# A change to a kernel

A Trainium2 kernel in raw Bass. Each change is traced through the code before it is run; then its result is given, and at the end why.

## The inputs

From the reference program:

~~~python
kernel_name = 'mk_flamingo_gated_d2_seqx_r4_cf8d42'
~~~

The reference program's inputs, by name, type and shape:

~~~text
x: float32 [16, 112, 256]
ctx_1024: float32 [16, 375, 256]
mask_BxS2_bk0: bool [16, 375]
g_xattn: float32 [2]
g_ffn: float32 [2]
L0_xattn_kv_gate: float32 []
L0_xattn_gamma_media: float32 [256]
L0_xattn_beta_media: float32 [256]
L0_xattn_gamma_lat: float32 [256]
L0_xattn_beta_lat: float32 [256]
L0_xattn_Wq: float32 [256, 512]
L0_xattn_Wk: float32 [256, 512]
L0_xattn_Wv: float32 [256, 512]
L0_xattn_Wout: float32 [512, 256]
L0_ffn_gate_w: float32 [8, 256]
L0_ffn_w1: float32 [8, 512, 256]
L0_ffn_w2: float32 [8, 256, 512]
L0_ffn_w3: float32 [8, 512, 256]
L1_xattn_g1: float32 [256]
L1_xattn_b1: float32 [256]
L1_xattn_g2: float32 [256]
L1_xattn_b2: float32 [256]
L1_xattn_Wq: float32 [256, 1024]
L1_xattn_Wkv: float32 [256, 2048]
L1_xattn_Wout: float32 [1024, 256]
L1_ffn_w1: float32 [1024, 256]
L1_ffn_conv_w: float32 [1024, 1, 3]
L1_ffn_conv_b: float32 [1024]
L1_ffn_w2: float32 [256, 1024]
~~~

## The kernel

This version passes the check below. Parts that the changes do not touch are left out, as marked.

~~~python
from contextlib import ExitStack
import concourse.bass as bass
from concourse import mybir
F32 = mybir.dt.float32
F16 = mybir.dt.float16
BF16 = mybir.dt.bfloat16
U8 = mybir.dt.uint8
I32 = mybir.dt.int32
ALU = mybir.AluOpType
ACT = mybir.ActivationFunctionType
AX = mybir.AxisListType
NSEQ, TOK, DIM = 16, 112, 256
CTX = 375
CT, CP = 3, 125
KEYS = TOK + CTX
KW = 488
KB = 2
HD = 64
EXPERTS, EB = 8, 4
FB = 8
CHUNK = 512
WSCALE = 64.0
# ... lines 23 to 35 left out
V_GAMMA, V_BETA, V_GLAT, V_BLAT = 0, 2, 4, 6
V_CONVW, V_CONVB = 16, 16 + 3 * FB
NVEC = V_CONVB + FB
V_GATED = NVEC
A_STEPS = 4 * NSEQ
PAIRS = A_STEPS + 8 * NSEQ
FIRST_STEP, LAST_STEP = -9, PAIRS + 21
PT_BUFS = 5
BATCHES = ((0, 6), (6, 16))
TILES = tuple((2 * TOK * (b - a) + EXPERTS * 127) // 128 for a, b in BATCHES)
SCATTERS = (3, 4)
XR_SLOTS = 10
def is_pair(j):
    return 0 <= j < PAIRS
# ... lines 50 to 55 left out
def start_b(n):
    return A_STEPS + 8 * n
def batch_of(n):
    return 0 if n < BATCHES[0][1] else 1
def routed(b):
    return 4 * (BATCHES[b][1] - 1) + 10
def scatters(b):
    n0, n1 = BATCHES[b]
    return [(n, k) for n in range(n0, n1) for k in range(2)]
def first_tile_step(b):
    return routed(b) + 4 + -(-len(scatters(b)) // SCATTERS[b])
def tile(b, i):
    return i + (TILES[0] if b else 0)
def micro(j):
    found = [None, None, None]
    for b in range(2):
        i = j - first_tile_step(b)
        if 0 <= i < TILES[b]:
            found[0], found[2] = ("up", b, i, 0), ("up", b, i, 1)
# ... lines 75 to 124 stand in the diff
FFN_SUM_STEP, FFN_STEP = 26, 32
L1_STEP = 41
# ... lines 127 to 131 left out
X0_TASKS = ("m_gate", "route", "wsum")
def ordinals():
    x0, x1 = [], []
    for j in range(FIRST_STEP, LAST_STEP + 1):
        if is_pair(j + 2):
            x0.append(("q", j + 2))
        for t in early(j):
            (x0 if t[0] in X0_TASKS else x1).append(t)
        found = micro(j)
        x0 += [m[:3] for m in found[:2] if m and m[0] == "down"]
        for t in late(j):
# ... lines 143 to 148 stand in the diff
            return stack.enter_context(nc.sbuf_tensor(name, shape, dt))
        def ps(name):
            return stack.enter_context(nc.psum_tensor(name, [128, 512], F32))
# ... lines 152 to 158 left out
        xs = [dram(f"moe_rows_{b}", (128 * TILES[b], 2 * DIM), F16) for b in range(2)]
        ys = [dram(f"moe_results_{b}", (128 * TILES[b], DIM), F32) for b in range(2)]
# ... lines 161 to 174 left out
        before = sb("earlier_token", [128, 128], F16)
# ... lines 176 to 191 left out
        kT = sb("keys", [128, 2, 2, KW], F16)
        vN = sb("values", [128, 2, 2, 4, 128], F16)
# ... lines 194 to 204 left out
        ctxb = sb("context", [128, 2, CT, DIM])
# ... lines 206 to 211 left out
        bn = sb("bn_stats", [128, 7, 6])
# ... lines 213 to 227 left out
        rt = {name: spare[0][0:TOK, each8 * i:each8 * (i + 1)].rearrange("p (n e) -> p n e", e=EXPERTS)
              for i, name in enumerate(("one1", "one2", "keep1", "keep2", "exp1", "exp2", "t1", "t2"))}
# ... lines 230 to 232 left out
        cmp_ = spare[0][:, 720:720 + max(TILES) * EXPERTS].rearrange("p (t e) -> p t e", e=EXPERTS)
        tex = spare[0][:, 960:960 + max(TILES)]
        late0, late1 = raw[:, 0], raw[:, 1]
        ctx_flat = ctxb[:].rearrange("p a t d -> p (a t d)")
# ... lines 237 to 243 left out
        xnf = late1[0:TOK, 0:DIM]
        xqh = late1[0:TOK, 256:256 + DIM // 2].bitcast(F16)
# ... lines 246 to 253 stand in the diff
        vectors_loaded = sem("vectors_loaded")
        gates_ready, gates_scaled = sem("gates_ready"), sem("gates_scaled")
# ... lines 256 to 275 left out
        k_ready, k_hi, k_split = sem("k_ready"), sem("k_hi"), sem("k_split")
        v_ready, v_hi, v_split = sem("v_ready"), sem("v_hi"), sem("v_split")
# ... lines 278 to 290 left out
        up_ready, tanh_ready, gated, act_split = (
            sem("up_ready"), sem("tanh_ready"), sem("gated"), sem("act_split"))
# ... lines 293 to 299 left out
        def w(chunk, part, col, n):
            at = (2 * chunk + part) * CHUNK + col
            return W[:, at:at + n]
        def expert_half(c, part):
            e, i = c // MOE_CHUNKS, c % MOE_CHUNKS
            if i < 4:
                return eup[:, e % 2, (2 * i + part) * CHUNK:(2 * i + part + 1) * CHUNK]
            return edown[:, e % 2, (2 * i - 8 + part) * CHUNK:(2 * i - 7 + part) * CHUNK]
        def expert_raw(c):
            e, i = c // MOE_CHUNKS, c % MOE_CHUNKS
# ... lines 310 to 315 stand in the diff
            half = (j - A_STEPS) // 4 % 2
            return L1_Q + half, L1_K + half, L1_V + half, 2
# ... lines 318 to 324 left out
        STEPS = range(FIRST_STEP, LAST_STEP + 8)
        @block.sync
        def _(sp):
            sp.dma_start(ctxb[0:CP, 0], ctx_in[0].rearrange("(t p) d -> p t d", p=CP)).then_inc(ctx_loaded[0], 16)
# ... lines 329 to 346 left out
            def load_expert(b, i, part):
# ... lines 348 to 357 left out
                else:
                    if t >= 2:
                        sp.wait_ge(x0_filled, X0_AT[("down",) + ((b, i - 2) if i >= 2 else (0, TILES[0] - 2 + i))])
                    sp.dma_start(edown[:, t % 2], down_dram[e]).then_inc(down_loaded[t % 2], 16)
            def store_result(b, i):
                t = tile(b, i)
                sp.wait_ge(x0_drained, X0_AT[("down", b, i)])
                sp.dma_start(ys[b][128 * i:128 * i + 128, :], yo[:, t % 2]).then_inc(y_stored[t % 2], 16)
# ... lines 366 to 374 left out
            for j in STEPS:
# ... lines 376 to 380 left out
                for b in range(2):
                    i = j - first_tile_step(b)
# ... lines 383 to 387 left out
                    if 0 <= i + 1 < TILES[b]:
                        load_rows(b, i + 1)
                    if 2 <= i + 1 < TILES[b]:
# ... lines 391 to 405 stand in the diff
            pool.memset(idf[:], 0.0)
            pool.memset(idh[:], 0.0)
# ... lines 408 to 412 left out
            pool.memset(growth[:, 0:CT], 1.0)
            pool.memset(growth[:, CT:CT + 1], 1.0 + LN_EPS)
            pool.memset(bias[:, 0:CT], LN_EPS)
            pool.memset(bias[:, CT:CT + 1], LN_EPS * LN_EPS)
# ... lines 417 to 420 left out
            pool.iota(tile_no[:], pattern=[[1, max(TILES)]], base=0, channel_multiplier=0,
# ... lines 422 to 437 left out
            def rstd(stage, n, cols):
                m, r = mv[stage], rs[stage]
                pool.wait_ge(stats_ready[stage], n + 1)
                after(pool.tensor_tensor(r[:, 0:cols], m[:, 0:cols, 1], growth[:, 0:cols], ALU.mult))
                after(pool.tensor_tensor(r[:, 0:cols], r[:, 0:cols], bias[:, 0:cols], ALU.add))
                pool.tensor_tensor(r[:, 0:cols], r[:, 0:cols], minus_half[:, 0:cols], ALU.pow)\
                    .then_inc(rstd_ready[stage], 1)
            def split_context(n, kb, layer):
                pool.wait_ge(x1_drained, X1_AT[("p_turn", n, kb)])
# ... lines 447 to 456 left out
            def split_latents(layer, n):
# ... lines 458 to 465 left out
                for i, (_, _, c) in enumerate(places):
                    for kb in range(KB):
                        scale, shift = latent_vec(c, kb)
# ... lines 469 to 492 left out
            def split_hidden(b, i, half):
# ... lines 494 to 496 left out
                if t >= 2:
                    pool.wait_ge(x0_filled, X0_AT[("down",) + ((b, i - 2) if i >= 2 else (0, TILES[0] - 2 + i))])
                pool.wait_ge(gated, h + 1)
                after(pool.tensor_copy(aT[:, t % 2, 0, 2 * half:2 * half + 2], f))
                pool.tensor_tensor(aT[:, t % 2, 1, 2 * half:2 * half + 2], f,
                                   aT[:, t % 2, 0, 2 * half:2 * half + 2], ALU.subtract).then_inc(act_split, 1)
# ... lines 503 to 510 left out
            def gather(n):
# ... lines 512 to 514 left out
                if n == BATCHES[b][0]:
                    last = tile(b, TILES[b] - 1)
# ... lines 517 to 520 left out
                for k in range(2):
                    pool.indirect_dma_start(
                        yg[:, k], None, ys[b],
# ... lines 524 to 537 stand in the diff
                        split_row(t[1])
                m = micro(j - 1)[2]
                if m:
# ... lines 541 to 547 stand in the diff
                        split_latents(1, t[1])
                if is_pair(j):
                    split_probs(2 * j)
                m = micro(j)[0]
# ... lines 552 to 555 left out
                if is_pair(j):
# ... lines 557 to 559 left out
                for b in range(2):
                    first = SCATTERS[b] * (j - routed(b) - 3)
# ... lines 562 to 568 stand in the diff
            def load_raw(r, at, n, src, col):
                act_e.dma_start(raw[:, at, 0:n * CHUNK], src[:, col * CHUNK:(col + n) * CHUNK])\
                    .then_inc(raw_loaded[at], 16)
# ... lines 572 to 574 left out
            act_e.activation(tgate[:], gates[:, 0:4], ACT.Tanh).then_inc(gates_ready, 1)
            def load_context(n):
                if n >= 2:
                    act_e.wait_ge(x1_filled, X1_AT[("p_turn", n - 2, 1)])
                act_e.dma_start(ctxb[0:CP, n % 2], ctx_in[n].rearrange("(t p) d -> p t d", p=CP))\
                    .then_inc(ctx_loaded[n % 2], 16)
            def spill_context(n):
                act_e.wait_ge(ctx_lo[1], 2 * n + 2)
                act_e.dma_start(kv_dram[n], kv[1][:, n % 2, :, :, TOK:KEYS]).then_inc(spilled[n % 2], 16)
# ... lines 584 to 616 left out
            def round_chunk(c):
                if c % 4 == 0:
                    act_e.wait_ge(raw_loaded[c // 4], 16)
                act_e.activation(w(c, 0, 0, CHUNK), raw4(c), ACT.Copy, scale=WSCALE).then_inc(l0_hi, 1)
            def round_expert(c):
# ... lines 622 to 626 left out
                act_e.activation(expert_half(c, 0), expert_raw(c), ACT.Copy, scale=WSCALE).then_inc(ex_hi, 1)
            def round_l1_chunk(c):
                if c % 4 == 0:
                    act_e.wait_ge(raw_loaded[c // 4 % 2], 16 * (7 + c // 8))
                act_e.activation(w(L0_CHUNKS + c, 0, 0, CHUNK), raw4(c), ACT.Copy, scale=WSCALE).then_inc(l1_hi, 1)
            def exp(u):
# ... lines 633 to 636 left out
                act_e.activation(S[:, u % 4, 0:KEYS], S[:, u % 4, 0:KEYS], ACT.Exp,
                                 bias=rmin[:, u % 4:u % 4 + 1], scale=-1.0,
                                 accum_out=rsum[:, g % 2, u % 8:u % 8 + 1])
            def round_probs(u):
                if u >= 4:
                    act_e.wait_ge(turned[(u - 4) % PT_BUFS], turns_done(u - 4))
                act_e.activation(PR[:, u % 4, 0, 0:KEYS], S[:, u % 4, 0:KEYS], ACT.Copy).then_inc(probs_ready, 1)
            def round_q(j):
# ... lines 645 to 647 left out
                act_e.activation(qT[:, j % 2, 0, :], bX0[:, 0:TOK], ACT.Copy, scale=-0.125 / WSCALE)\
                    .then_inc(q_hi, 1)
            def round_k(j):
# ... lines 651 to 669 stand in the diff
                if t >= 2:
                    act_e.wait_ge(y_stored[t % 2], 16 * (t // 2))
                act_e.activation(yo[:, t % 2], bX0[:, 0:DIM], ACT.Copy).then_inc(x0_drained, 1)
            def part(task):
                name, n = task[0], task[1]
                if name == "p_turn":
                    kb = task[2]
                    act_e.wait_ge(x1_drained, X1_AT[task])
                    if n >= 2:
                        act_e.wait_ge(spilled[n % 2], 16 * (n // 2))
                    act_e.activation(kv[1][:, n % 2, kb, 0, TOK:KEYS], rawT[:, kb], ACT.Identity,
                                     scale=vec[:, 8 + kb + V_GAMMA:9 + kb + V_GAMMA],
                                     bias=vec[:, 8 + kb + V_BETA:9 + kb + V_BETA]).then_inc(ctx_hi[1], 1)
                elif name == "b_lat":
                    act_e.wait_ge(x1_drained, X1_AT[task])
                    if n >= 2:
                        act_e.wait_ge(v_ready, start_b(n - 1))
                    for kb in range(KB):
                        scale, shift = latent_vec(8 + V_GLAT, kb)
                        last = act_e.activation(kv[1][:, n % 2, kb, 0, 0:TOK], latT[:, kb], ACT.Identity,
                                                scale=scale, bias=shift)
                    last.then_inc(lat_hi[1], 1)
                elif name == "o_turn":
                    act_e.wait_ge(x1_filled, X1_AT[task])
                    act_e.activation(oT[:, 0], bX1[:, 0:4 * TOK].rearrange("p (m t) -> p m t", m=4),
                                     ACT.Copy).then_inc(o_hi, 1)
                elif name == "m_turn":
                    slot = n % XR_SLOTS
                    act_e.wait_ge(m_normed, n + 1)
                    if n == XR_SLOTS - 1:
                        act_e.wait_ge(rows_zeroed, 32)
                    if n >= XR_SLOTS:
                        act_e.wait_ge(scattered[0], 16 * len(scatters(0)))
                    act_e.activation(xr[0:TOK, slot, 0:DIM], xnm[:], ACT.Copy).then_inc(row_hi, 1)
                elif name == "f_up":
                    conv(n, task[2])
            def round_context(n):
                if n >= 2:
                    act_e.wait_ge(v_ready, 4 * (n - 1))
                for kb in range(KB):
                    act_e.wait_ge(x1_drained, X1_AT[("p_turn", n, kb)])
                    act_e.activation(kv[0][:, n % 2, kb, 0, TOK:KEYS], rawT[:, kb], ACT.Identity,
                                     scale=vec[:, kb + V_GAMMA:kb + V_GAMMA + 1],
                                     bias=vec[:, kb + V_BETA:kb + V_BETA + 1]).then_inc(ctx_hi[0], 1)
            def round_latents(n):
                act_e.wait_ge(x1_drained, X1_AT[("p_lat", n)])
                if n == 0:
                    act_e.wait_ge(gates_scaled, 1)
                for dst, c in ((latq[:, n % 2], V_GLAT), (kv[0][:, n % 2, :, :, 0:TOK], V_GATED)):
                    for kb in range(KB):
                        scale, shift = latent_vec(c, kb)
                        last = act_e.activation(dst[:, kb, 0], latT[:, kb], ACT.Identity, scale=scale, bias=shift)
                last.then_inc(lat_hi[0], 1)
            def conv(n, j):
                act_e.wait_ge(x1_drained, X1_AT[("f_up", n, j)])
                for i in range(4):
                    b = 4 * j + i
                    last = act_e.activation(hacts[n % 2][:, b, :], hpads[j][:, i, 0:TOK], ACT.Identity,
                                            scale=vec[:, V_CONVW + b:V_CONVW + b + 1],
                                            bias=vec[:, V_CONVB + b:V_CONVB + b + 1])
                last.then_inc(conv_begun, 1)
            def conv_tanh(n, j):
                act_e.wait_ge(conv_done, 2 * n + j + 1)
                act_e.activation(hpads[j][:, :, 1:TOK + 1], hacts[n % 2][:, 4 * j:4 * j + 4, :], ACT.Tanh, scale=0.5)\
                    .then_inc(ffn_tanh, 1)
            act_e.wait_ge(zeros_set, 1)
# ... lines 736 to 752 stand in the diff
                if is_pair(j):
                    exp(2 * j)
# ... lines 755 to 783 stand in the diff
                    round_l1_chunk(c)
                for b in range(2):
                    if j == routed(b) + 2:
                        act_e.wait_ge(route_shifted, b + 1)
                        nb = BATCHES[b][1] - BATCHES[b][0]
# ... lines 789 to 798 stand in the diff
                pe.wait_ge(scores_masked, 2 * j)
                for n, (a, b) in enumerate(PASSES):
                    for h in range(2):
                        r = slice(HD * h, HD * h + HD)
                        last = pe.matmul(bS[h][0:TOK, 0:KW], qT[r, j % 2, a, :], kT[r, j % 2, b, :],
# ... lines 804 to 806 left out
            def proj_q(j):
# ... lines 808 to 811 left out
                for kb in range(KB):
                    for a, b in PASSES:
                        rhs = latq[:, n % 2, kb, b, :] if layer == 0 else kv[1][:, n % 2, kb, b, 0:TOK]
                        last = pe.matmul(bX0[:, 0:TOK], w(wq + kb * step, a, 128 * (j % 4), 128), rhs,
                                         start=i == 0, stop=i == 5)
                        i += 1
                last.then_inc(x0_filled, 1)
# ... lines 819 to 825 stand in the diff
                        last = pe.matmul(bK[:, 0:KW], w(wk + kb * step, a, 128 * (j % 4), 128),
                                         kv[layer][:, n % 2, kb, b, 0:KW], start=i == 0, stop=i == 5)
                        i += 1
                last.then_inc(k_ready, 1)
# ... lines 830 to 836 stand in the diff
                        for a, b in PASSES:
                            last = pe.matmul(bV[:, 128 * t:128 * t + 128],
# ... lines 839 to 843 left out
            def sum_values(j):
                pe.wait_ge(v_split, j + 1)
                for h in range(2):
# ... lines 847 to 852 left out
                    for t in range(4):
                        for a, b in PASSES:
                            at = TOK * (4 * a + t)
                            last = pe.matmul(bO[:, col:col + HD], PT[u % PT_BUFS][:, at:at + 128],
                                             vN[:, j % 2, b, t, HD * h:HD * h + HD], start=i == 0, stop=i == 11)
                            i += 1
                    last.then_inc(values_summed, 1)
            def up(b, i, half):
                t = tile(b, i)
                h = 2 * t + half
# ... lines 863 to 869 stand in the diff
                    for kb in range(KB):
                        for a, c in PASSES:
                            at = (2 * (2 * mat + kb) + a) * CHUNK + 128 * m
                            last = pe.matmul(bH[:, 128 * q:128 * q + 128], eup[:, t % 2, at:at + 128],
# ... lines 874 to 876 left out
            def down(b, i):
# ... lines 878 to 882 left out
                for m in range(EB):
                    for a, c in PASSES:
                        at = (2 * (m // 2) + c) * CHUNK + DIM * (m % 2)
                        last = pe.matmul(bX0[:, 0:DIM], aT[:, t % 2, a, m, :], edown[:, t % 2, at:at + DIM],
# ... lines 887 to 889 left out
            def expert(m):
                if m and m[0] == "up":
                    up(m[1], m[2], m[3])
                elif m:
                    down(m[1], m[2])
            def part(task):
# ... lines 896 to 934 left out
                elif name == "m_gate":
                    pe.wait_ge(x1_drained, X1_AT[("m_turn", n)])
# ... lines 937 to 989 left out
            for j in STEPS:
# ... lines 991 to 995 left out
                if is_pair(j):
                    scores(j)
                if is_pair(j + 2):
# ... lines 999 to 1001 left out
                    if j + 2 in (4 * n, start_b(n)):
                        pe.wait_ge(kv_ready[layer], n + 1)
                        if layer:
# ... lines 1005 to 1014 stand in the diff
                if is_pair(j - 2):
                    sum_values(j - 2)
                for t in late(j):
                    part(t)
                expert(m[2])
        @block.vector
        def _(dve):
# ... lines 1022 to 1048 left out
            def quantise_ffn_weights(j):
# ... lines 1050 to 1060 left out
                if 0 <= i < 8:
                    chunk, at = raw4(i), i * CHUNK
# ... lines 1063 to 1066 left out
                    dve.tensor_scalar(wffn[:, at:at + CHUNK], chunk, 1.0, None, ALU.min).then_inc(ffn_rounded, 1)
            def mask_scores(u):
# ... lines 1069 to 1072 left out
                dve.tensor_tensor_reduce(out=S[:, u % 4, 0:KEYS], in0=bS[u % 2][0:TOK, 0:KEYS],
                                         in1=mask[:, m, 0:KEYS], scale=1.0, scalar=3.0e38,
                                         op0=ALU.add, op1=ALU.min,
                                         accum_out=rmin[:, u % 4:u % 4 + 1]).then_inc(scores_masked, 1)
            def split_q(j):
                dve.wait_ge(q_hi, j + 1)
                dve.scalar_tensor_tensor(qT[:, j % 2, 1, :], bX0[:, 0:TOK], -0.125 / WSCALE, qT[:, j % 2, 0, :],
# ... lines 1080 to 1090 stand in the diff
                dve.wait_ge(values_summed, 8 * g + 8)
                if g:
                    dve.wait_ge(x1_filled, X1_AT[("o_turn", g - 1)])
                dve.reciprocal(rinv[:], rsum[:, g % 2])
                dve.drain()
                dve.tensor_tensor(wide[:].rearrange("p (h d) -> p h d", h=8),
                                  bO[0:TOK, :].rearrange("p (h d) -> p h d", h=8),
                                  rinv[:].rearrange("p (h o) -> p h o", o=1).to_broadcast([TOK, 8, HD]),
                                  ALU.mult).then_inc(out_normed, 1)
            def stats(stage, n):
                at = 4 + "MBF".index(stage)
# ... lines 1102 to 1113 stand in the diff
                    dve.bn_aggr(mv["P"][0:CP, t, :], bn[0:CP, t, :])
                dve.bn_aggr(mv["P"][0:TOK, CT, :], bn[0:TOK, CT, :]).then_inc(stats_ready["P"], 1)
            def p_apply(n):
                dve.wait_ge(rstd_ready["P"], n + 1)
                r = rs["P"]
                for t in range(CT):
                    last = dve.tensor_scalar(ctxb[0:CP, n % 2, t, :], ctxb[0:CP, n % 2, t, :],
                                             mv["P"][0:CP, t, 0:1], r[0:CP, t:t + 1], ALU.subtract, ALU.mult)
                last.then_inc(ctx_normed, 1)
                if n:
                    dve.wait_ge(x1_filled, X1_AT[("p_lat", n - 1)])
                dve.tensor_scalar(xn[:], X[:, n], mv["P"][0:TOK, CT, 0:1], r[0:TOK, CT:CT + 1],
                                  ALU.subtract, ALU.mult).then_inc(lat_normed, 1)
# ... lines 1127 to 1130 left out
            def m_apply(n):
                if n:
                    dve.wait_ge(x1_filled, X1_AT[("m_turn", n - 1)])
                    dve.wait_ge(row_ready, n)
                apply_x("M", n, xnm[:]).then_inc(m_normed, 1)
            def b_apply(n):
                dve.wait_ge(x1_filled, X1_AT[("b_lat", n - 1) if n else ("p_lat", NSEQ - 1)])
                apply_x("B", n, xn[:]).then_inc(b_normed, 1)
            def combine(n):
                dve.wait_ge(gathered, 32 * (n + 1))
                for k in range(2):
                    last = dve.scalar_tensor_tensor(X[:, n], yg[:, k], R[:, k, n:n + 1], X[:, n],
                                                    ALU.mult, ALU.add)
                    dve.drain()
                dve.memset(rinv[0:1, 0:1], 0.0).then_inc(combined, 1)
                dve.drain()
# ... lines 1147 to 1178 left out
            def place_rows(b):
# ... lines 1180 to 1183 left out
                tiles, first, ends, each = (cnt[:, i] for i in range(4))
# ... lines 1185 to 1219 left out
            def weigh_experts(b):
                n0, n1 = BATCHES[b]
# ... lines 1222 to 1235 left out
                dve.tensor_scalar(R[:, :, n0:n1], rv[:, 0:2, 0:nb], tgs[0:TOK, 2:3], None, ALU.mult)
                dve.drain()
# ... lines 1238 to 1249 stand in the diff
                dve.drain()
                dve.tensor_reduce(fs[:, 0:1], xnf, AX.X, ALU.max, apply_absolute_value=True)
                dve.drain()
                dve.tensor_scalar(fs[:, 0:1], fs[:, 0:1], QMIN_SCALE, None, ALU.max)
                dve.drain()
                dve.reciprocal(fs[:, 1:2], fs[:, 0:1])
                dve.tensor_scalar(fs[:, 2:3], fs[:, 0:1], qfac[0:TOK, 0:1], None, ALU.mult)
# ... lines 1257 to 1262 stand in the diff
            def f_scale(n, j):
                h = hacts[n % 2][:, 4 * j:4 * j + 4, :]
                dve.tensor_tensor(h, h, rate2.rearrange("p (o t) -> p o t", o=1).to_broadcast([128, 4, TOK]), ALU.mult)
                dve.drain()
                dve.tensor_scalar(h, h, ROUND, None, ALU.add)
                dve.drain()
            def f_round(n):
                dve.tensor_scalar(q2T, hacts[n % 2], ROUND, None, ALU.subtract).then_inc(q2_ready, 1)
            def f_act(n, j):
                dve.wait_ge(ffn_tanh, 2 * n + j + 1)
                dve.scalar_tensor_tensor(hacts[n % 2][:, 4 * j:4 * j + 4, :], hpads[j][:, :, 1:TOK + 1], 1.0,
                                         hacts[n % 2][:, 4 * j:4 * j + 4, :], ALU.add, ALU.mult).then_inc(ffn_act, 1)
                dve.drain()
            def f_conv(n, j, tap):
                dve.wait_ge(conv_begun, 2 * n + j + 1)
                if tap == 2:
                    dve.drain()
                for i in range(4):
                    b = 4 * j + i
                    c = V_CONVW + FB * tap + b
                    last = dve.scalar_tensor_tensor(hacts[n % 2][:, b, :], hpads[j][:, i, tap:tap + TOK], vec[:, c:c + 1],
                                                    hacts[n % 2][:, b, :], ALU.mult, ALU.add)
                if tap == 2:
                    last.then_inc(conv_done, 1)
            def part(task):
# ... lines 1288 to 1292 left out
                if name == "p_turn":
# ... lines 1294 to 1297 left out
                    dve.tensor_copy(rawT[:, kb], bX1[:, 0:CTX]).then_inc(x1_drained, 1)
# ... lines 1299 to 1317 left out
                elif name == "m_gate":
                    dve.tensor_copy(LG[:, n], bX0[0:TOK, 0:EXPERTS]).then_inc(x0_drained, 1)
# ... lines 1320 to 1328 left out
                elif name == "f_turn":
                    dve.tensor_copy(xqT, bX1h[:, 0:KB * TOK].rearrange("p (k t) -> p k t", k=KB))
                    dve.tensor_copy(rate, bX1[:, 256:256 + TOK]).then_inc(x1_drained, 1)
# ... lines 1332 to 1340 left out
                elif name == "f_max":
                    j = task[2]
                    dve.tensor_reduce(fs[:, 3 + j:4 + j], bX1[0:TOK, :], AX.X, ALU.max,
# ... lines 1344 to 1352 left out
                elif name == "f_rate":
                    dve.tensor_copy(rate2, bX1[:, 0:TOK]).then_inc(x1_drained, 1)
                    dve.drain()
                elif name == "f_down":
                    dve.scalar_tensor_tensor(X[:, n], bX1[0:TOK, 0:DIM], fs[:, 5:6], X[:, n], ALU.mult, ALU.add)\
                        .then_inc(x1_drained, 1)
# ... lines 1359 to 1408 stand in the diff
                    if j == routed(b) + 2:
# ... lines 1410 to 1424 stand in the diff
           L0_xattn_beta_media, L0_xattn_gamma_lat, L0_xattn_beta_lat, L0_xattn_Wq, L0_xattn_Wk,
           L0_xattn_Wv, L0_xattn_Wout, L0_ffn_gate_w, L0_ffn_w1, L0_ffn_w2, L0_ffn_w3, L1_xattn_g1,
# ... lines 1427 to 1468 left out
~~~

## The check

Each version is built for the chip and then run in the instruction-level simulator with its race detector on. The run must end, and the outputs must be finite and agree with the reference within bounds. A version can fail by a data race, a semaphore race, a deadlock, NaN or inf, wrong values, a read of memory that it has not written, or a refusal by the build. The simulator fills memory that was never written with NaN and refuses most reads of bytes that still belong to an earlier tile.

## Change 1, to the kernel above

~~~diff
--- before.py
+++ after.py
@@ -75,50 +75,53 @@
         if 0 <= i - 1 < TILES[b]:
             found[1] = ("down", b, i - 1)
     return found
+def slack(g):
+    return 0 if g in (BATCHES[0][1] - 1, BATCHES[1][1] - 1) else 1
+def combine_step(n):
+    return start_b(n) - (6 if n in (BATCHES[0][0], BATCHES[1][0]) else 7)
+def p_step(n, first, at):
+    return max(4 * n + at, first)
 def early(j):
     tasks = []
-    if j % 4 == 2 and 0 <= (j - 10) // 4 < NSEQ:
-        tasks.append(("m_gate", (j - 10) // 4))
-    if j % 4 == 1 and 0 <= (j - 9) // 4 < NSEQ:
-        tasks.append(("m_turn", (j - 9) // 4))
-    if j % 4 == 2 and 0 <= (j - 6) // 4 < PAIRS // 4:
-        tasks.append(("o_turn", (j - 6) // 4))
-    if j % 4 == 3 and 0 <= (j - 7) // 4 < PAIRS // 4:
-        tasks.append(("o_proj", (j - 7) // 4))
+    for n in range(NSEQ):
+        if j == 4 * n + 10 + slack(n):
+            tasks.append(("m_gate", n))
+        if j == 4 * n + 9 + slack(n):
+            tasks.append(("m_turn", n))
+    for g in range(PAIRS // 4):
+        if j == 4 * g + 6 + slack(g):
+            tasks.append(("o_turn", g))
+        if j == 4 * g + 7 + slack(g):
+            tasks.append(("o_proj", g))
+    for n in range(NSEQ):
+        if j == start_b(n) + 26:
+            tasks.append(("f_down", n))
     for b in range(2):
         if j == routed(b) + 2:
             tasks.append(("route", b))
     if j == WSUM_STEP:
         tasks.append(("wsum", 0))
-    for n in range(NSEQ):
-        at = j - start_b(n)
-        if at == 16:
-            tasks.append(("f_up", n, 1))
-        if at == 20:
-            tasks.append(("f_max", n, 0))
-        if at == 25:
-            tasks.append(("f_rate", n))
     return tasks
 def late(j):
     tasks = []
-    if j % 4 == 1 and 0 <= (j + 7) // 4 < NSEQ:
-        tasks.append(("p_turn", (j + 7) // 4, 0))
-    if j % 4 == 2 and 0 <= (j + 6) // 4 < NSEQ:
-        tasks.append(("p_turn", (j + 6) // 4, 1))
-    if j % 4 == 3 and 0 <= (j + 5) // 4 < NSEQ:
-        tasks.append(("p_lat", (j + 5) // 4))
     for n in range(NSEQ):
+        if j == 4 * n - 8:
+            tasks.append(("p_turn", n, 0))
+        if j == 4 * n - 7:
+            tasks.append(("p_turn", n, 1))
+        if j == 4 * n - 6:
+            tasks.append(("p_lat", n))
         at = j - start_b(n)
-        if at == -4:
+        if at == -5:
             tasks.append(("b_lat", n))
-        if at == 14:
+        if at == 16:
             tasks.append(("f_turn", n))
-        if at == 15:
-            tasks.append(("f_up", n, 0))
-        if at == 24:
-            tasks.append(("f_max", n, 1))
-        if at == 27:
-            tasks.append(("f_down", n))
+        if at in (17, 18):
+            tasks.append(("f_up", n, at - 17))
+        if at in (20, 21):
+            tasks.append(("f_max", n, at - 20))
+        if at == 22:
+            tasks.append(("f_rate", n))
     return tasks
 EXPERT_STEP = 1
 WSUM_STEP = 31
@@ -143,6 +146,24 @@
             (x0 if t[0] in X0_TASKS else x1).append(t)
     return {t: i + 1 for i, t in enumerate(x0)}, {t: i + 1 for i, t in enumerate(x1)}
 X0_AT, X1_AT = ordinals()
+def with_experts(j):
+    return micro(j)[0] is not None
+RING = 3
+def ring_uses():
+    uses = []
+    for j in range(FIRST_STEP, LAST_STEP + 1):
+        m = micro(j)
+        if is_pair(j + 2):
+            uses.append(("k", j + 2))
+        if m[0]:
+            uses.append(m[0])
+        if is_pair(j):
+            uses.append(("v", j))
+        if m[2]:
+            uses.append(m[2])
+    return uses
+RING_USES = ring_uses()
+RING_AT = {use: i for i, use in enumerate(RING_USES)}
 def build(nc, x_in, ctx_in, mask_in, weights_in, ffn_in, vectors_in, router_in, gates_in, out):
     with ExitStack() as stack:
         def sb(name, shape, dt=F32):
@@ -246,8 +267,8 @@
         xqT = late1[:, 384:384 + TOK].bitcast(F16).rearrange("p (k t) -> p k t", k=KB)
         yg = late1[0:TOK, 512:512 + 2 * DIM].rearrange("p (a d) -> p a d", a=2)
         bS = [ps("bank_scores_0"), ps("bank_scores_1")]
-        bK, bV, bO, bH, bX0, bX1 = (ps(n) for n in (
-            "bank_keys", "bank_values", "bank_out", "bank_hidden", "bank_x0", "bank_x1"))
+        bR = [ps(f"bank_ring_{i}") for i in range(RING)]
+        bO, bX0, bX1 = ps("bank_out"), ps("bank_x0"), ps("bank_x1")
         bX1h = bX1[:].bitcast(F16)
         pool_own = sem("pool_own")
         consts_set, zeros_set = sem("consts_set"), sem("zeros_set")
@@ -310,6 +331,8 @@
             return raw[:, e % 2, i * CHUNK:(i + 1) * CHUNK]
         def raw4(i):
             return raw[:, (i // 4) % 2, (i % 4) * CHUNK:(i % 4 + 1) * CHUNK]
+        def bank(*use):
+            return bR[RING_AT[use] % RING]
         def layer_chunks(j):
             if j < A_STEPS:
                 return L0_Q, L0_K, L0_V, 1
@@ -391,15 +414,17 @@
                         load_expert(b, i + 1, 0)
                     if 2 <= i < TILES[b]:
                         load_expert(b, i, 1)
-                    if 0 <= i - 2 < TILES[b]:
-                        store_result(b, i - 2)
                 for n in range(NSEQ):
-                    if j == start_b(n) + 28:
+                    if j == start_b(n) + 27:
                         sp.wait_ge(out_ready, n + 1)
                         sp.dma_start(out[n], X[:, n]).then_inc(stored, 16)
                 if is_pair(j):
                     for u in (2 * j, 2 * j + 1):
                         turn_probs(u)
+                for b in range(2):
+                    i = j - first_tile_step(b)
+                    if 0 <= i - 1 < TILES[b]:
+                        store_result(b, i - 1)
             sp.wait_ge(stored, 16 * NSEQ)
         @block.gpsimd
         def _(pool):
@@ -524,14 +549,14 @@
                         bass.IndirectOffsetOnAxis(ap=idx[:, k, n:n + 1], axis=0)).then_inc(gathered, 16)
             pool.wait_ge(zeros_set, 1)
             for j in STEPS:
-                if (j + 8) % 4 == 0 and 0 <= (j + 8) // 4 < NSEQ:
-                    rstd("P", (j + 8) // 4, CT + 1)
-                if (j - 8) % 4 == 0 and 0 <= (j - 8) // 4 < NSEQ:
-                    rstd("M", (j - 8) // 4, 1)
                 for n in range(NSEQ):
+                    if j == p_step(n, -8, -10):
+                        rstd("P", n, CT + 1)
+                    if j == 4 * n + 8 + slack(n):
+                        rstd("M", n, 1)
                     if j == start_b(n) - 5:
                         rstd("B", n, 1)
-                    if j == start_b(n) + 12:
+                    if j == start_b(n) + 14:
                         rstd("F", n, 1)
                 for t in early(j - 1):
                     if t[0] == "m_turn":
@@ -541,7 +566,7 @@
                     split_hidden(m[1], m[2], m[3])
                 if (j + 3) % 4 == 0 and 0 <= (j + 3) // 4 < NSEQ:
                     split_latents(0, (j + 3) // 4)
-                for t in late(j - 1):
+                for t in late(j - 2):
                     if t[0] == "p_turn":
                         split_context(t[1], t[2], 1)
                     if t[0] == "b_lat":
@@ -562,7 +587,7 @@
                     for n, k in scatters(b)[max(first, 0):max(first + SCATTERS[b], 0)]:
                         scatter(b, n, k)
                 for n in range(NSEQ):
-                    if j == start_b(n) - 7:
+                    if j == combine_step(n) - 1:
                         gather(n)
         @block.scalar
         def _(act_e):
@@ -651,19 +676,21 @@
                 act_e.wait_ge(k_ready, j + 1)
                 if j >= 2:
                     act_e.wait_ge(scores_ready, 2 * (j - 1))
-                act_e.activation(kT[:, j % 2, 0, :], bK[:, 0:KW], ACT.Copy, scale=1 / WSCALE).then_inc(k_hi, 1)
+                act_e.activation(kT[:, j % 2, 0, :], bank("k", j)[:, 0:KW], ACT.Copy, scale=1 / WSCALE)\
+                    .then_inc(k_hi, 1)
             def round_v(j):
                 act_e.wait_ge(v_ready, j + 1)
                 if j >= 2:
                     act_e.wait_ge(values_summed, 2 * (j - 1))
-                act_e.activation(vN[:, j % 2, 0], bV[:].rearrange("p (t d) -> p t d", t=4), ACT.Copy,
+                act_e.activation(vN[:, j % 2, 0], bank("v", j)[:].rearrange("p (t d) -> p t d", t=4), ACT.Copy,
                                  scale=1 / WSCALE).then_inc(v_hi, 1)
             def round_hidden(b, i, half):
                 h = 2 * tile(b, i) + half
                 act_e.wait_ge(up_ready, h + 1)
                 if h >= 2:
                     act_e.wait_ge(act_split, h - 1)
-                act_e.activation(act[:, h % 2], bH[:, 0:256], ACT.Tanh, scale=0.5 / WSCALE).then_inc(tanh_ready, 1)
+                act_e.activation(act[:, h % 2], bank("up", b, i, half)[:, 0:256], ACT.Tanh, scale=0.5 / WSCALE)\
+                    .then_inc(tanh_ready, 1)
             def copy_result(b, i):
                 t = tile(b, i)
                 act_e.wait_ge(x0_filled, X0_AT[("down", b, i)])
@@ -736,17 +763,19 @@
             for j in STEPS:
                 if j == FIRST_STEP:
                     load_context(1)
-                if (j + 10) % 4 == 0 and 2 <= (j + 10) // 4 < NSEQ:
-                    load_context((j + 10) // 4)
-                if (j + 3) % 4 == 0 and 0 <= (j + 3) // 4 < NSEQ:
-                    spill_context((j + 3) // 4)
+                for n in range(2, NSEQ):
+                    if j == max(4 * n - 14, FIRST_STEP + 1):
+                        load_context(n)
+                if (j + 2) % 4 == 0 and 0 <= (j + 2) // 4 < NSEQ:
+                    spill_context((j + 2) // 4)
                 for n in range(NSEQ):
                     if j == start_b(n) - (6 if n < 2 else 7):
                         reload_context(n)
                 if -9 <= j < -7:
                     for c in range(4 * (j + 9), 4 * (j + 10)):
                         round_chunk(c)
-                if is_pair(j - 1):
+                m = micro(j)
+                if is_pair(j - 1) and not with_experts(j - 1):
                     round_v(j - 1)
                 if is_pair(j + 2):
                     round_q(j + 2)
@@ -755,29 +784,27 @@
                     exp(2 * j + 1)
                 if is_pair(j + 2):
                     round_k(j + 2)
+                if m[0]:
+                    round_hidden(m[0][1], m[0][2], m[0][3])
+                for t in early(j):
+                    part(t)
                 if is_pair(j):
                     act_e.drain()
                     round_probs(2 * j)
                     round_probs(2 * j + 1)
                 load_weights(j)
-                for t in early(j):
+                for t in late(j - 1):
                     part(t)
+                if with_experts(j):
+                    round_v(j)
+                if m[1]:
+                    copy_result(m[1][1], m[1][2])
                 if (j + 4) % 4 == 0 and 0 <= (j + 4) // 4 < NSEQ:
                     round_context((j + 4) // 4)
-                m = micro(j)
-                if m[0]:
-                    round_hidden(m[0][1], m[0][2], m[0][3])
-                if m[1]:
-                    copy_result(m[1][1], m[1][2])
-                for t in late(j):
-                    part(t)
-                if (j + 4) % 4 == 0 and 0 <= (j + 4) // 4 < NSEQ:
                     round_latents((j + 4) // 4)
-                if m[2]:
-                    round_hidden(m[2][1], m[2][2], m[2][3])
                 for n in range(NSEQ):
-                    if j - start_b(n) in (18, 20):
-                        conv_tanh(n, (j - start_b(n) - 18) // 2)
+                    if j - start_b(n) in (19, 20):
+                        conv_tanh(n, j - start_b(n) - 19)
                 for c in expert_chunks(j):
                     round_expert(c)
                 for c in l1_chunk(j):
@@ -789,10 +816,23 @@
                         for i in (1, 2):
                             last = act_e.activation(rt[f"exp{i}"][:, 0:nb], rt[f"exp{i}"][:, 0:nb], ACT.Exp)
                         last.then_inc(route_exp, 1)
+                if m[2]:
+                    round_hidden(m[2][1], m[2][2], m[2][3])
         @block.tensor
         def _(pe):
             pe.wait_ge(consts_set, 1)
             pe.wait_ge(zeros_set, 1)
+            def ring_free(*use):
+                i = RING_AT[use] - RING
+                if i < 0:
+                    return
+                last = RING_USES[i]
+                if last[0] == "k":
+                    pe.wait_ge(k_split, last[1] + 1)
+                elif last[0] == "v":
+                    pe.wait_ge(v_split, last[1] + 1)
+                else:
+                    pe.wait_ge(gated, 2 * tile(last[1], last[2]) + last[3] + 1)
             def scores(j):
                 pe.wait_ge(x0_drained, X0_AT[("q", j)])
                 pe.wait_ge(k_split, j + 1)
@@ -819,7 +859,8 @@
             def proj_k(j):
                 layer, n = layer_of(j), seq_of(j)
                 _, wk, _, step = layer_chunks(j)
-                pe.wait_ge(k_split, j)
+                ring_free("k", j)
+                bK = bank("k", j)
                 i = 0
                 for kb in range(KB):
                     for a, b in PASSES:
@@ -830,7 +871,8 @@
             def proj_v(j):
                 layer, n = layer_of(j), seq_of(j)
                 _, _, wv, step = layer_chunks(j)
-                pe.wait_ge(v_split, j)
+                ring_free("v", j)
+                bV = bank("v", j)
                 for t in range(4):
                     i = 0
                     for kb in range(KB):
@@ -863,7 +905,8 @@
                 if half == 0:
                     pe.wait_ge(up_loaded[t % 2], 16 * (t // 2 + 1))
                     pe.wait_ge(xt_loaded[t % 2], 16 * (t // 2 + 1))
-                pe.wait_ge(gated, h)
+                ring_free("up", b, i, half)
+                bH = bank("up", b, i, half)
                 for q in range(4):
                     mat, m = q // 2, 2 * half + q % 2
                     k = 0
@@ -1005,10 +1048,10 @@
                             pe.wait_ge(kvb_loaded[n % 2], 16 * (n // 2 + 1))
                     proj_q(j + 2)
                     proj_k(j + 2)
+                m = micro(j)
+                expert(m[0])
                 for t in early(j):
                     part(t)
-                m = micro(j)
-                expert(m[0])
                 if is_pair(j):
                     proj_v(j)
                 expert(m[1])
@@ -1080,11 +1123,11 @@
                                          ALU.mult, ALU.subtract).then_inc(x0_drained, 1)
             def split_k(j):
                 dve.wait_ge(k_hi, j + 1)
-                dve.scalar_tensor_tensor(kT[:, j % 2, 1, :], bK[:, 0:KW], 1 / WSCALE, kT[:, j % 2, 0, :],
+                dve.scalar_tensor_tensor(kT[:, j % 2, 1, :], bank("k", j)[:, 0:KW], 1 / WSCALE, kT[:, j % 2, 0, :],
                                          ALU.mult, ALU.subtract).then_inc(k_split, 1)
             def split_v(j):
                 dve.wait_ge(v_hi, j + 1)
-                dve.scalar_tensor_tensor(vN[:, j % 2, 1].rearrange("p t d -> p (t d)"), bV[:], 1 / WSCALE,
+                dve.scalar_tensor_tensor(vN[:, j % 2, 1].rearrange("p t d -> p (t d)"), bank("v", j)[:], 1 / WSCALE,
                                          vN[:, j % 2, 0].rearrange("p t d -> p (t d)"),
                                          ALU.mult, ALU.subtract).then_inc(v_split, 1)
             def norm_out(g):
@@ -1102,12 +1145,13 @@
                 dve.bn_stats(bn[0:TOK, at, :], X[:, n])
                 dve.drain()
                 dve.bn_aggr(mv[stage][0:TOK, 0, :], bn[0:TOK, at, :]).then_inc(stats_ready[stage], 1)
-            def p_norm(n):
+            def p_norm_context(n):
                 dve.wait_ge(ctx_loaded[n % 2], 16 * (n // 2 + 1))
+                for t in range(CT):
+                    dve.bn_stats(bn[0:CP, t, :], ctxb[0:CP, n % 2, t, :])
+            def p_norm_rest(n):
                 if n < 2:
                     dve.wait_ge(x_loaded, 16 * (n + 1))
-                for t in range(CT):
-                    dve.bn_stats(bn[0:CP, t, :], ctxb[0:CP, n % 2, t, :])
                 dve.bn_stats(bn[0:TOK, CT, :], X[:, n])
                 dve.drain()
                 for t in range(CT):
@@ -1238,12 +1282,13 @@
             def gate_hidden(b, i, half):
                 h = 2 * tile(b, i) + half
                 a = act[:, h % 2]
+                bH = bank("up", b, i, half)
                 dve.wait_ge(tanh_ready, h + 1)
                 dve.scalar_tensor_tensor(a, a, 1.0, bH[:, 0:256], ALU.add, ALU.mult)
                 dve.drain()
                 dve.scalar_tensor_tensor(a, a, 0.5 / (WSCALE * WSCALE), bH[:, 256:512], ALU.mult, ALU.mult)\
                     .then_inc(gated, 1)
-            def f_apply(n):
+            def f_scale_rows(n):
                 if n:
                     dve.wait_ge(x1_filled, X1_AT[("f_turn", n - 1)])
                 apply_x("F", n, xnf)
@@ -1257,6 +1302,7 @@
                 dve.drain()
                 dve.tensor_scalar(fs[:, 1:2], fs[:, 1:2], QMAX, None, ALU.mult)
                 dve.drain()
+            def f_round_rows(n):
                 dve.tensor_scalar(xnf, xnf, fs[:, 1:2], ROUND, ALU.mult, ALU.add)
                 dve.drain()
                 dve.tensor_scalar(xqh, xnf, ROUND, None, ALU.subtract).then_inc(xq_ready, 1)
@@ -1359,50 +1405,68 @@
                     dve.drain()
                     dve.memset(rinv[0:1, 0:1], 0.0).then_inc(out_ready, 1)
             for j in STEPS:
+                m = micro(j)
                 if is_pair(j):
                     mask_scores(2 * j)
                     mask_scores(2 * j + 1)
-                if is_pair(j - 1):
-                    split_v(j - 1)
+                if is_pair(j + 1) and not with_experts(j - 1):
+                    split_k(j + 1)
+                for t in late(j - 1):
+                    part(t)
+                for g in range(PAIRS // 4):
+                    if slack(g) and j == 4 * g + 6:
+                        norm_out(g)
                 if is_pair(j + 2):
                     split_q(j + 2)
-                for t in early(j):
-                    part(t)
-                if (j + 9) % 4 == 0 and 0 <= (j + 9) // 4 < NSEQ:
-                    p_norm((j + 9) // 4)
+                if is_pair(j - 1) and not with_experts(j - 1):
+                    split_v(j - 1)
+                for n in range(NSEQ):
+                    if j == p_step(n, -9, -12):
+                        p_norm_context(n)
+                    if j == p_step(n, -9, -11):
+                        p_norm_rest(n)
+                    if j == p_step(n, -8, -9):
+                        p_apply(n)
                 if -9 <= j < -7:
                     for c in range(4 * (j + 9), 4 * (j + 10)):
                         split_chunk(c)
-                if (j + 8) % 4 == 0 and 0 <= (j + 8) // 4 < NSEQ:
-                    p_apply((j + 8) // 4)
-                if (j - 7) % 4 == 0 and 0 <= (j - 7) // 4 < NSEQ:
-                    stats("M", (j - 7) // 4)
-                if (j - 8) % 4 == 0 and 0 <= (j - 8) // 4 < NSEQ:
-                    m_apply((j - 8) // 4)
                 for n in range(NSEQ):
                     at = j - start_b(n)
+                    if j == combine_step(n):
+                        combine(n)
                     if at == -6:
-                        combine(n)
                         stats("B", n)
                     if at == -5:
                         b_apply(n)
-                    if at == 11:
+                    if at == 13:
                         stats("F", n)
-                    if at == 12:
-                        f_apply(n)
-                    if at in (16, 17, 18, 19):
-                        f_conv(n, (at - 16) // 2, 1 + at % 2)
-                    if at in (19, 21):
-                        f_act(n, (at - 19) // 2)
-                    if at in (25, 26):
-                        f_scale(n, at - 25)
-                    if at == 26:
+                    if at == 15:
+                        f_scale_rows(n)
+                    if at == 16:
+                        f_round_rows(n)
+                    if at in (18, 19):
+                        f_conv(n, at - 18, 1)
+                        f_conv(n, at - 18, 2)
+                    if at in (20, 21):
+                        f_act(n, at - 20)
+                    if at in (23, 24):
+                        f_scale(n, at - 23)
+                    if at == 24:
                         f_round(n)
                 for c in expert_chunks(j - 1):
                     split_expert(c)
                 quantise_ffn_weights(j)
                 for c in l1_chunk(j - 1):
                     split_l1_chunk(c)
+                if m[0]:
+                    gate_hidden(m[0][1], m[0][2], m[0][3])
+                for t in early(j):
+                    part(t)
+                for n in range(NSEQ):
+                    if j == 4 * n + 7 + slack(n):
+                        stats("M", n)
+                    if j == 4 * n + 8 + slack(n):
+                        m_apply(n)
                 for b in range(2):
                     if j in (routed(b), routed(b) + 1):
                         choose_experts(b, j - routed(b))
@@ -1410,15 +1474,13 @@
                         place_rows(b)
                     if j == routed(b) + 3:
                         weigh_experts(b)
-                m = micro(j)
-                if m[0]:
-                    gate_hidden(m[0][1], m[0][2], m[0][3])
-                if is_pair(j + 2):
+                if with_experts(j) and is_pair(j + 2):
                     split_k(j + 2)
-                if is_pair(j - 2) and (j - 2) % 4 == 3:
-                    norm_out((j - 2) // 4)
-                for t in late(j):
-                    part(t)
+                for g in range(PAIRS // 4):
+                    if not slack(g) and j == 4 * g + 5:
+                        norm_out(g)
+                if with_experts(j):
+                    split_v(j)
                 if m[2]:
                     gate_hidden(m[2][1], m[2][2], m[2][3])
 def kernel(x, ctx_1024, mask_BxS2_bk0, g_xattn, g_ffn, L0_xattn_kv_gate, L0_xattn_gamma_media,
~~~

### Trace

1. Hunks in order.
- `early`, `late`, `slack`, `combine_step`, `p_step`: retime x1 and x0 tasks; f_up, f_max, f_rate go late, f_down early.
- `ring_uses`, `RING_AT`: new schedule table.
- PSUM: bK, bV, bH become bR[0..2].
- SP: `store_result` one step earlier and after `turn_probs`; output store at +27.
- Pool: rstd, gather, `late(j - 2)` splits retimed.
- ACT: bank lookups; load, spill, late parts, `round_v`, `round_hidden`, `conv_tanh` reordered.
- PE: `ring_free` replaces waits on k_split, v_split, gated; `expert(m[0])` precedes early.
- DVE: `p_norm` and `f_apply` split in two; the step loop reordered.

2. Does the ring table match PE's order? PE issues `proj_k(j + 2)`, `expert(m[0])`, `proj_v(j)`, then `expert(m[2])`; the table appends k, m[0], v, m[2]. `found[0]` is ("up", b, i, 0), the same key as `bank("up", b, i, half)`. PSUM total is 2 + 3 + 3 = 8 banks, all that the Trainium skill's PSUM page gives per partition. The order agrees.

3. Is a ring bank refilled while a reader remains? A k bank is read by `round_k`, then by `split_k` after `k_hi`; `k_split` is later than both. A v bank has the same chain. A hidden bank is read by Tanh, then by both gate instructions; `gated` rises on the last. The waits `last[1] + 1` and `2 * tile + half + 1` match sequential counters. Earlier reads and refills cannot overlap, and ACT and DVE never share a bank unordered.

4. Can the ring deadlock? In steady non-expert steps, k(j+2) needs v(j-2), split in DVE step j-1; v(j) needs k(j+1), split early in DVE step j after masks whose scores PE has already issued. In steady expert steps, k(j+2) needs u0(j-1), u0 needs v(j-1), v(j) needs u1(j-1), and u1 needs k(j+2). DVE runs gate(m[0]), `split_k(j + 2)`, `split_v(j)`, gate(m[2]); ACT runs `round_k`, `round_hidden(m[0])`, `round_v(j)`, `round_hidden(m[2])`. Both follow PE's order.

5. Transitions: batch 0 has (1344 + 1016)//128 = 18 tiles, and its first step is 30 + 4 + 4 = 38. Step 38: split_k(39) early, because step 37 is not expert, split_v(37), then split_k(40) and split_v(38) at the end. u0 at 38 waits for k(39), v(38) for v(37), u1 for k(40): each is released before its consumer. Step 55 ends with split_k(57); step 56 skips it by `not with_experts(j - 1)`; step 57 does split_k(58). Batch 1 has 25 tiles at 79..103. No split is lost or repeated; the first is k(0) at step -1.

6. Attention buffers: `round_k(J)` waits for scores(J-2), issued at PE step J-2, the same step. `round_v(j)` in expert steps waits for sum_values(j-2), which PE issues in step j before m[2]. Slack norm_out(g) at 4g+6 waits for values of 4g+3, summed at PE step 4g+5; PE's next group begins sum_values(4g+4) in step 4g+6, and norm_out precedes `split_q` there. Whether PE waits for out_normed before overwriting bO, and the rsum reuse wait in `exp`, stand in left-out lines. The printed waits make no cycle.

7. Does x1 order hold? PE issues early(j), then late(j); `ordinals` counts the same way. DVE drains late(j-1) before early(j). ACT p_turn, b_lat and f_up run in late(j-1) at step j, behind `x1_drained`. ACT's early parts precede late(j-1): o_turn waits for PE early(j), which needs DVE's late(j-1) drain, and that drain does not wait for ACT's later late part. No cycle.

8. Context prologue: n=0 has context and rest at -9, rstd and apply at -8, p_turn at -8. n=1 has context at -8, rest at -7, rstd at -6, apply at -5, after p_lat(0) fills at PE -6. `for n` puts apply(0) before context(1) in step -8. load_context(2) at -6 waits for p_turn(0,1) from PE -7. `dve.drain()` in `p_norm_rest` still separates bn_stats from bn_aggr.

9. Latent and spill timing: p_turn(n,1) reaches ACT at 4n-6, pool split at 4n-5, spill at 4n-2. spill(15) is at 58, ahead of reload_context(0) in the same ACT step, and uses slot 1 while reload uses slot 0. b_lat(0) is issued at 59, rounded at 60, split at 61, needed by proj at 62. Timing is in order.

10. Is X complete when stats read it? Slack o_proj(n) is at 4n+8, with stats M afterwards in that step; rstd and m_apply are at 4n+9, m_turn at 4n+10. For n=5 and 15 the last m_gate is at routed(b), before `choose_experts`. Stats M now directly follows the o_proj part, and the Trainium skill's VectorE page warns that same-engine reads can be stale. Before the change, stats F at start_b+11 directly followed o_proj(17+2n) at that same step, so the same part-to-bn_stats adjacency already existed; the part's tail is left out. Stats F is now one step later than its o_proj, at 13 against 12.

11. FFN chain: stats 13, rstd 14, scale rows 15, round rows 16, f_turn late 16, f_up late 17 and 18, DVE drain and ACT conv at 18 and 19. f_conv waits for `conv_begun`, which follows DVE's x1_drained, so hpads is ordered; tap 2 has a drain after tap 1. conv_tanh at 19 and 20 waits for conv_done; f_act at 20 and 21 waits for ffn_tanh; f_max fills at 20 and 21 and drains at 21 and 22; f_rate drains at 23 before f_scale; f_round 24, f_down 26.

12. Do neighbouring sequences collide there? Sequence n+1 is eight steps behind. Its fs[:,0:3] write comes at n's step 23, after f_max drained at 22; its f_turn drain is at 25, after rate2's use at 24. q2T lives 24..26 while the next xqT is written at 25. xqT is late1 words 384..496; q2T's address is left out, so an alias cannot be established.

13. Expert output: down(17) is at 56, copied by ACT and stored by SP in step 56 after `turn_probs`; gather(0) is at 57, combine at 58 before stats B. Batch 1 stores its last at 104, gather(6) is at 105. SP's wait on x0_drained depends on ACT step j, whose inputs were loaded by earlier SP lines. The f_down memset of rinv follows a drain, so norm_out's read is past.

14. Forecast: the riskiest access is PE refilling a shared ring bank; `ring_free`, with counters that rise after both readers, closes it. The step-by-step waits form no cycle. Residual doubt is in left-out aliases and waits. A pass is the likelier result.

Verdict before the run: it passes the check (chance of passing: 77 in 100).

### Result

The version passed the check. It also gave the right result on a Trainium2 chip.

## Why change 1 passed

A near version deadlocked:

~~~text
DeadlockException: Deadlock detected!
simulate(): machine quiescent with 44 timeline(s) still parked — deadlock:
  core 0 I-1684: parked on SemWait { wait: SyncWait { sync_type: semaphore, id: 185, ant_name: Some("up_ready"), wait_mode: sem_ge_imm, wait_value: Some(60), wait_reg: None }, receive_overhead_ns: 0 }
  core 0 I-19893: parked on SemWait { wait: SyncWait { sync_type: semaphore, id: 169, ant_name: Some("x1_drained"), wait_mode: sem_ge_imm, wait_value: Some(119), wait_reg: None }, receive_overhead_ns: 29 }
~~~

From that version to this one:

~~~diff
--- before.py
+++ after.py
@@ -94,4 +94,7 @@
         if j == 4 * g + 7 + slack(g):
             tasks.append(("o_proj", g))
+    for n in range(NSEQ):
+        if j == start_b(n) + 26:
+            tasks.append(("f_down", n))
     for b in range(2):
         if j == routed(b) + 2:
@@ -120,6 +123,4 @@
         if at == 22:
             tasks.append(("f_rate", n))
-        if at == 26:
-            tasks.append(("f_down", n))
     return tasks
 EXPERT_STEP = 1
@@ -415,5 +416,5 @@
                         load_expert(b, i, 1)
                 for n in range(NSEQ):
-                    if j == start_b(n) + 28:
+                    if j == start_b(n) + 27:
                         sp.wait_ge(out_ready, n + 1)
                         sp.dma_start(out[n], X[:, n]).then_inc(stored, 16)
~~~

The tightest place is the single bank `bX1`, filled on PE by early and late tasks and drained in that order.

In the near version `f_down` stood in `late` at 26. `start_b(0) + 26` is step 90, which is also `start_b(1) + 18`, so `late(90)` held `f_down(0)` and then `f_up(1, 1)`. Recounting `ordinals`, `f_down(0)` is x1 task 119, the value parked on `x1_drained`. That instruction is likely PE's fill for `f_up(1, 1)`; the message names neither engine nor task.

DVE drains `late(90)` only in step 91, after `gate_hidden(m[2])` of step 90. That gate needs `tanh_ready`, and ACT's Tanh needs `up_ready` 60: tile 29 (batch 1, `i` = 11), half 1, also step 90. PE issues this half in `expert(m[2])`, after `late(90)`. The cycle closes.

Here `early` holds `("f_down", n)`. DVE runs `for t in early(j)` after the `m[0]` gate and before the `m[2]` gate, so task 119 drains within step 90. Every late step then has at most one x1 task. The rule comes from the code: with one x1 bank, a second late fill needs a drain that DVE reaches only in the next step.

The trace in hindsight. The forecast was right. Steps 4 and 7 carried it: the ring order and the x1 order form no cycle. One sentence of step 4 is false: "Both follow PE's order" holds for ACT, but in expert steps DVE runs gate(m[0]) before `split_k(j + 2)`, while PE issues `proj_k(j + 2)` before `expert(m[0])`. The swap is harmless, because the m[0] half reuses the bank of v(j-1), and the first ring use that needs the split of k(j+2) is the m[2] half. Step 10 is too wide: before the change, stats F directly followed o_proj(17+2n) only for n=0; for later n, `f_conv` and `f_act` of sequence n-1 (its step 19) ran in between. The adjacency it cites did exist. Recounted: 18 and 25 tiles, steps 38 to 55 and 79 to 103.

One gap remains. Step 12 asks whether neighbouring sequences collide but compares only SBUF tensors; it does not note that 26 of one sequence is 18 of the next in `bX1`, and step 11 lists "f_down 26" without saying why it is early.

Steps 6, 9, 10 and 12 touch left-out lines: the `bO` and `rsum` waits, the reload body, the tail of the o_proj part, q2T's address. The check found no fault there, and the chip run gave the right result.

To carry over. When tasks sharing one PSUM bank are retimed across overlapping sequences, list which fall in the same step, and check that the drain between two fills does not stand behind work that the filling engine issues only after the second fill.
